# A change to a kernel

A Trainium2 kernel in Tile. Each change is traced through the code before it is run; then its result is given, and at the end why.

## The inputs

The reference program's inputs, by name, type and shape:

~~~text
x: float32 [32, 128, 128]
cond_1024: float32 [32, 128]
L0_cond_weight: float32 [128, 128]
L0_attn_W_qkv: float32 [128, 3072]
L0_attn_W_out: float32 [1024, 128]
L0_cond2_W_f: float32 [128, 128]
L0_cond2_b_f: float32 [128]
L0_cond2_W_i: float32 [128, 128]
L0_cond2_b_i: float32 [128]
L0_cond2_W_h: float32 [128, 128]
L0_cond2_b_h: float32 [128]
L0_ffn_cn_w1: float32 [128, 128]
L0_ffn_cn_b1: float32 [128]
L0_ffn_cn_w2: float32 [128, 64]
L0_ffn_cn_b2: float32 [64]
L0_ffn_cn_w3: float32 [64, 32]
L0_ffn_cn_b3: float32 [32]
L0_ffn_cn_w4: float32 [32, 1]
L0_ffn_cn_b4: float32 [1]
L0_ffn_gc_w1: float32 [128, 64]
L0_ffn_gc_b1: float32 [64]
L0_ffn_gc_w2: float32 [64, 32]
L0_ffn_gc_b2: float32 [32]
L0_ffn_gc_w3: float32 [32, 1]
L0_ffn_gc_b3: float32 [1]
L0_ffn_adaptive_range: float32 [1]
L1_cond_gate_w: float32 [384, 4]
L1_cond_gate_b: float32 [4]
L1_cond_time_w: float32 [128, 8]
L1_cond_time_b: float32 [8]
L1_cond_ew1: float32 [4, 128, 512]
L1_cond_eb1: float32 [4, 512]
L1_cond_ew2: float32 [4, 512, 128]
L1_cond_eb2: float32 [4, 128]
L1_cond_sw1: float32 [128, 512]
L1_cond_sb1: float32 [512]
L1_cond_sw2: float32 [512, 128]
L1_cond_sb2: float32 [128]
L1_attn_Wq: float32 [128, 128]
L1_attn_bq: float32 [128]
L1_attn_Wk: float32 [128, 128]
L1_attn_bk: float32 [128]
L1_attn_Wv: float32 [128, 128]
L1_attn_bv: float32 [128]
L1_attn_gamma: float32 [128]
L1_attn_beta: float32 [128]
L1_cond2_base_layer: float32 [128, 128]
L1_cond2_w1: float32 [128, 128]
L1_cond2_b1: float32 [128]
L1_cond2_w2: float32 [128, 2048]
L1_cond2_b2: float32 [2048]
L1_cond2_ln_g: float32 [128]
L1_cond2_ln_b: float32 [128]
L1_ffn_slot_init: float32 [64, 128]
L1_ffn_w1: float32 [256, 64]
L1_ffn_b1: float32 [64]
L1_ffn_w2: float32 [64, 64]
L1_ffn_b2: float32 [64]
L1_ffn_tau: float32 [1]
L1_ffn_Wih: float32 [384, 128]
L1_ffn_Whh: float32 [384, 128]
L1_ffn_bih: float32 [384]
L1_ffn_bhh: float32 [384]
L1_ffn_wq: float32 [128, 32]
L1_ffn_bq: float32 [32]
L1_ffn_wk: float32 [128, 32]
L1_ffn_bk: float32 [32]
L1_ffn_wv: float32 [128, 128]
L1_ffn_bv: float32 [128]
L1_ffn_ln_g: float32 [128]
L1_ffn_ln_b: float32 [128]
L1_ffn_wvp: float32 [128, 128]
L1_ffn_bvp: float32 [128]
L1_ffn_wo: float32 [128, 128]
L1_ffn_bo: float32 [128]
~~~

## The kernel

This version passes the check below. Parts that the changes do not touch are left out, as marked.

~~~python
import math
from contextlib import ExitStack
import numpy as np
import concourse.bacc as bacc
import concourse.bass as bass
import concourse.tile as tile
from concourse import mybir
from concourse.bass_utils import run_bass_kernel_spmd
F32 = mybir.dt.float32
BF16 = mybir.dt.bfloat16
U32 = mybir.dt.uint32
I32 = mybir.dt.int32
AF = mybir.ActivationFunctionType
ALU = mybir.AluOpType
AX = mybir.AxisListType
P = 128
B = 32
S = 128
D = 128
NT = B * S
CB = 4
CH = CB * S
NCH = NT // CH
NEG = -1e30
IMM = -3.0e38
LH = S // 3
def _rows(a):
    a = np.asarray(a)
    out = np.zeros((P, a.shape[1]), np.float32)
    out[: a.shape[0]] = a
    return out
def _col(v):
    v = np.asarray(v)
    return v.reshape(v.shape[0], 1)
def _rep(v, n=P):
    v = np.asarray(v).reshape(1, -1)
    return np.broadcast_to(v, (n, v.shape[1]))
def _const_causal():
    q, k = np.arange(P)[:, None], np.arange(P)[None, :]
    return np.where(k <= q, 0.0, NEG).astype(np.float32)
def _const_twist():
    t = np.zeros((P, P), np.float32)
    for j in range(P):
        t[(j + 64) % P, j] = 1.0 if j < 32 or j >= 96 else -1.0
    return t
def _const_headmask():
    p, j = np.arange(P)[:, None] % 32 // 8, np.arange(4)[None, :]
    return np.where(p == j, 1.0 / math.sqrt(8.0), 0.0).astype(np.float32)
def _const_rankmask():
    p, j = np.arange(P)[:, None] // 8, np.arange(16)[None, :]
    return (p == j).astype(np.float32)
def _const_reset():
    r = np.ones((P, CH), np.float32)
    r[:, ::S] = 0.0
    return r
def _const_before():
    e, j = np.arange(4)[:, None], np.arange(4)[None, :]
    return np.broadcast_to((j < e).astype(np.float32).reshape(1, 16), (2 * CB, 16))
EW = 512 + 512 + 4 + 1 + S
def _expert_rows(c):
    s = np.arange(S)
    tokens = np.ones((4, S), np.float32)
    tokens[1, (s >= LH) & (s < 2 * LH)] = 0.0
    tokens[2, s < LH] = 0.0
# ... lines 65 to 70 left out
    ]
    return np.concatenate(parts, axis=2).astype(np.float32).reshape(P, 4 * EW)
def _packs(i):
    g = lambda n: np.asarray(i[n])
# ... lines 75 to 78 left out
    base = [
        ("ident", np.eye(P, dtype=np.float32)),
        ("causal", _const_causal()),
        ("cond_w", g("L0_cond_weight")),
        ("condT", cond.T),
        ("cond", cond),
        ("ones", np.ones((P, P), np.float32)),
        ("hmask", _const_headmask()),
        ("umask", _const_rankmask()),
        ("eps8", np.full((P, 1), 1e-8, np.float32)),
        ("b_f", _col(g("L0_cond2_b_f"))),
        ("b_i", _col(g("L0_cond2_b_i"))),
        ("b_h", _col(g("L0_cond2_b_h"))),
        ("cn_b1", _col(n0("cn_b1"))),
        ("cn_b2", _col(np.tile(n0("cn_b2"), 2))),
        ("cn_b3", _col(np.tile(n0("cn_b3"), 2))),
# ... lines 95 to 109 left out
        ("f_b1", _col(np.tile(f("b1"), 2))),
# ... lines 111 to 123 left out
    mix = [
# ... lines 125 to 130 left out
        ("cn_w3", np.tile(n0("cn_w3"), (2, 1))),
        ("cn_w4", np.tile(np.broadcast_to(n0("cn_w4"), (32, P)), (2, 1))),
# ... lines 133 to 137 left out
    moe = [
        ("gate_w", c("gate_w").reshape(3, P, 4).transpose(1, 0, 2).reshape(P, 12)),
        ("time_w", c("time_w")),
        ("gate_b", _rep(c("gate_b"), 2 * CB)),
        ("time_b", _rep(c("time_b"), 2 * CB)),
        ("before", _const_before()),
        ("experts", _rep(np.arange(4, dtype=np.float32), 2 * CB)),
        ("row0", 4.0 * np.arange(P, dtype=np.float32)[:, None]),
        ("sw1", c("sw1")),
        ("sw2", c("sw2").reshape(4, P, D).transpose(1, 0, 2).reshape(P, 4 * D)),
    ]
    attn1 = [
        ("wq", g("L1_attn_Wq")),
        ("wk", g("L1_attn_Wk")),
        ("wv", g("L1_attn_Wv")),
        ("bv", _rep(g("L1_attn_bv"))),
        ("a_base", g("L1_cond2_base_layer")),
    ]
    lowr = [
        ("a_w1", g("L1_cond2_w1")),
        ("a_w2", g("L1_cond2_w2").reshape(P, 2, P, 8).transpose(0, 1, 3, 2).reshape(P, 16 * P)),
    ]
    ffn = [
        ("f_w1a", f("w1")[:D]),
        ("f_w1b", np.tile(f("w1")[D:], (1, 2))),
        ("f_w2", np.tile(f("w2"), (2, 1))),
        ("f_slotT", f("slot_init").T),
# ... lines 165 to 167 left out
        ("f_wk", f("wk")),
        ("f_wv", f("wv")),
        ("f_wvpT", f("wvp").T),
        ("f_wo", f("wo")),
        ("f_b2", _rep(f("b2"))),
        ("f_bv", _rep(f("bv"))),
        ("f_bo", _rep(f("bo"))),
    ]
    expert = [("expert", _expert_rows(c))]
    return {"expert": expert, "base": base, "attn0": attn0, "mix": mix, "moe": moe, "attn1": attn1, "ffn": ffn, "lowr": lowr}
class Staggered:
    def __init__(self, *lags):
        self.lags, self.items, self.t = lags, [], 0
    def push(self, *stages):
        self.items.append(stages)
        self._step()
    def _step(self):
        for k, lag in enumerate(self.lags):
            n = self.t - lag
            if 0 <= n < len(self.items) and k < len(self.items[n]) and self.items[n][k]:
                self.items[n][k]()
        self.t += 1
    def flush(self):
        for _ in range(max(self.lags)):
            self._step()
def program(ctx, tc, out, xT, packs, where):
    nc = tc.nc
    V, G, A, T = nc.vector, nc.gpsimd, nc.scalar, nc.tensor
    wpool = ctx.enter_context(tc.tile_pool(name="weights", bufs=1))
    psum = ctx.enter_context(tc.tile_pool(name="psum", bufs=8, space=bass.MemoryType.PSUM))
    small = ctx.enter_context(tc.tile_pool(name="small", bufs=1))
    loaded = {}
    def load(name, pool, eng):
        ap = packs[name]
        t = pool.tile([P, ap.shape[1]], F32, tag="w_" + name, name="w_" + name)
        n = ap.shape[1]
        step = 2048
        for c0 in range(0, n, step):
            c1 = min(n, c0 + step)
            eng.dma_start(t[:, c0:c1], ap[:, c0:c1])
        loaded[name] = t
    def w(name):
        pack, rows, c0, n = where[name]
        return loaded[pack][:rows, c0 : c0 + n]
    def ps():
        return psum.tile([P, 512], F32, tag="ps", name="ps")
    def mm(out_, lhsT, rhs, start=True, stop=True):
        T.matmul(out_, lhsT=lhsT, rhs=rhs, start=start, stop=stop)
    def inner(ap, n):
        return ap.unsqueeze(2).to_broadcast([ap.shape[0], ap.shape[1], n])
    def outer(ap, n):
        return ap.unsqueeze(1).to_broadcast([ap.shape[0], n, ap.shape[1]])
    def tt(eng, out_, a, b, op):
        eng.tensor_tensor(out_, a, b, op)
    X = wpool.tile([P, NT], F32, tag="X", name="X")
    load("base", wpool, nc.sync)
    for g in range(NCH):
        (nc.sync if g % 2 else nc.scalar).dma_start(X[:, bass.ts(g, CH)], xT[:, bass.ts(g, CH)])
    def col(g):
        return X[:, bass.ts(g, CH)]
    def b3(ap):
        return ap.rearrange("p (b s) -> p b s", s=S)
    ident = w("ident")
    ones = w("ones")
    causal = w("causal")
    condT = w("condT")
    def stile(shape, name):
        return small.tile(shape, F32, tag=name, name=name)
    def rstd_of(var, shape, name, eps):
        t = stile(shape, name)
        V.tensor_scalar(t, var, eps, None, ALU.add)
        A.activation(t, t, AF.Sqrt)
        V.reciprocal(t, t)
        return t
    ysT = stile([P, B], "ysT")
    V.tensor_scalar(ysT, condT, float(1.0 / np.sqrt(np.float32(D))), None, ALU.mult)
    ys2 = stile([P, B], "ys2")
    tt(V, ys2, ysT, ysT, ALU.mult)
# ... lines 246 to 258 left out
    p_ae = ps()
    T.transpose(p_ae[:, :B], ae, ident[:B, :B])
    V.tensor_scalar(aeT, p_ae[:, :B], w("a_ln_g"), w("a_ln_b"), ALU.mult, ALU.add)
    def act(*args, **kwargs):
        return tc.keep_in_program_order(A.activation(*args, **kwargs))
    silu_c = stile([P, B], "silu_c")
    mpool = ctx.enter_context(tc.tile_pool(name="mixs", bufs=2))
    with (
        tc.tile_pool(name="a0w", bufs=1) as aw,
        tc.tile_pool(name="a0", bufs=2) as pool,
    ):
# ... lines 270 to 276 left out
        ident16 = wpool.tile([P, P], BF16, tag="ident16", name="ident16")
        V.tensor_copy(ident16, ident)
        causal16 = aw.tile([P, P], BF16, tag="causal16", name="causal16")
        V.tensor_copy(causal16, causal)
        zeros = wpool.tile([P, S], F32, tag="zeros", name="zeros")
        G.memset(zeros, 0.0)
        def const(name, src, scale):
            t = stile([P, 1], name)
            V.tensor_scalar(t, src, scale, None, ALU.mult)
            return t
# ... lines 287 to 291 left out
        def modulated(g):
            bs = slice(g * CB, (g + 1) * CB)
            xs = pool.tile([P, CH], F32, tag="xs", name="xs", bufs=1)
            tt(G, b3(xs), b3(col(g)), inner(ysT[:, bs], S), ALU.mult)
            p = ps()
            mm(p, w("cond_w"), xs)
            hTs[g] = pool.tile([P, CH], F32, tag="hT", name="hT")
            tt(V, b3(hTs[g]), b3(p), inner(dT[:, bs], S), ALU.mult)
        def projections(h):
            g, u = h // 2, h % 2
            qks[h], vs[h] = {}, {}
            def qk(i):
                c0 = (4 * u + i // 2) * P + (i % 2) * 1024
                p = ps()
                mm(p, w_qkv[:, c0 : c0 + P], hTs[g])
                t = pool.tile([P, CH], F32, tag="qk", name="qk", bufs=16)
                act(t, p, AF.Copy, scale=1.0 if i % 2 else 0.125)
                qks[h][i] = t
            def vv(b):
                c0 = 2048 + u * 512
                p = ps()
                mm(p, hTs[g][:, bass.ts(b, S)], w_qkv[:, c0 : c0 + 512])
                t = pool.tile([P, 8, 64], F32, tag="v", name="v", bufs=8)
                act(t, p.rearrange("p (h d) -> p h d", d=64), AF.Copy)
                vs[h][b] = t
            return [lambda i=i: qk(i) for i in range(8)] + [lambda b=b: vv(b) for b in range(4)]
        def unit(h, b):
# ... lines 319 to 321 left out
            if b == 0:
                oTs[h] = pool.tile([P, 4, CH], F32, tag="oT", name="oT")
            def scores():
                two = [ps(), ps()]
                for par in range(2):
                    mm(two[par], ident16, outer(causal16, 4), stop=False)
                for i in range(4):
                    for par in range(2):
                        r = slice(64 * par, 64 * par + 64)
                        mm(two[par][:, bass.ts(i, S)], qks[h][2 * i][r, cs], qks[h][2 * i + 1][r, cs], start=False, stop=(i == 3))
                s = pool.tile([P, 8, S], F32, tag="s_sb", name="s_sb", bufs=5)
                nm = pool.tile([P, 8], F32, tag="s_max", name="s_max", bufs=5)
                for par in range(2):
                    V.tensor_reduce(nm[:, 4 * par : 4 * par + 4], b3(two[par]), AX.X, ALU.max, negate=True)
                    for i in range(4):
                        j = 4 * par + i
                        act(s[:, j], two[par][:, bass.ts(i, S)], AF.Exp, bias=nm[:, j : j + 1])
                sm = pool.tile([P, 8], F32, tag="s_sum", name="s_sum", bufs=5)
                V.tensor_reduce(sm, s, AX.X, ALU.add)
                V.reciprocal(sm, sm)
                tt(G, s, s, inner(sm, S), ALU.mult)
                at["s"] = s
            def turned():
                pT = pool.tile([P, 8, S], F32, tag="pT", name="pT", bufs=3)
                for par in range(2):
                    p = ps()
                    for i in range(4):
                        T.transpose(p[:, bass.ts(i, S)], at["s"][:, 4 * par + i, :], ident)
                    if par:
                        V.tensor_copy(pT[:, 4:8], b3(p))
                    else:
                        act(pT[:, 0:4], b3(p), AF.Copy)
                at["pT"] = pT
            def values():
                p = ps()
                for i in range(4):
                    for par in range(2):
                        mm(p[64 * par : 64 * par + 64, bass.ts(i, S)], vs[h][b][:, 2 * i + par, :], at["pT"][:, 4 * par + i, :])
                V.tensor_copy(oTs[h][:, :, cs], b3(p))
            def projected():
                u = h % 2
                p = ps()
                for m in range(4):
                    mm(p, w_out[:, bass.ts(4 * u + m, D)], oTs[h][:, m, :], start=(m == 0), stop=(m == 3))
                tt(V, col(g), col(g), p, ALU.add)
            return [scores, turned, values] + ([projected] if b == CB - 1 else [])
        Fs = {}
        def recurrence(g, three):
            bs = slice(g * CB, (g + 1) * CB)
            F = mpool.tile([P, CH], F32, tag="F", name="F", bufs=3)
            I, C, R = three
# ... lines 373 to 398 left out
        def twisted(g0, cyc):
# ... lines 400 to 403 left out
            def first():
                at["h1"] = []
                for g in gs:
                    p = ps()
                    mm(p, w("cn_w1"), Fs[g])
                    h1 = mpool.tile([P, CH], F32, tag="h1", name="h1")
                    act(h1, p, AF.Gelu, bias=w("cn_b1"))
                    at["h1"].append(h1)
                if cyc == 0:
                    gct = mpool.tile([P, nb], F32, tag="gct", name="gct")
# ... lines 414 to 418 left out
                    at["g1"] = mpool.tile([64, nb], F32, tag="g1", name="g1")
                    act(at["g1"], p[:64, :nb], AF.Gelu, bias=w("gc_b1"))
            def second():
                p = ps()
                for k in range(2):
                    mm(p[64 * k : 64 * k + 64], w("cn_w2"), at["h1"][k])
                at["h2"] = mpool.tile([P, CH], F32, tag="h2", name="h2", bufs=1)
                act(at["h2"], p, AF.Gelu, bias=w("cn_b2"))
                if cyc == 0:
                    p = ps()
                    mm(p[:32, :nb], w("gc_w2"), at["g1"])
                    at["g2"] = mpool.tile([32, nb], F32, tag="g2", name="g2")
                    act(at["g2"], p[:32, :nb], AF.Gelu, bias=w("gc_b2"))
            def third():
# ... lines 433 to 436 left out
                at["h3"] = mpool.tile([64, CH], F32, tag="h3", name="h3", bufs=1)
                act(at["h3"], p[:64], AF.Gelu, bias=w("cn_b3"))
                if cyc == 0:
                    p = ps()
                    mm(p[:, :nb], w("gc_w3"), at["g2"])
                    tg = mpool.tile([P, nb], F32, tag="tg", name="tg")
                    act(tg, p[:, :nb], AF.Tanh, bias=hb3, scale=0.5)
                    cBs[g0] = mpool.tile([P, nb], F32, tag="cB", name="cB")
                    V.tensor_scalar(cBs[g0], tg, ar7, 0.1, ALU.mult, ALU.add)
            def fourth():
# ... lines 447 to 450 left out
                for k, g in enumerate(gs):
                    th = mpool.tile([P, CH], F32, tag="th", name="th")
# ... lines 453 to 459 left out
                    if cyc == 2:
                        tt(G, col(g), col(g), Fs[g], ALU.add)
            return [first, second, third, fourth]
        picks = {}
        table = packs["expert"].rearrange("p (e c) -> (p e) c", e=4)
        def routed(g0):
            nb = 2 * CB
            bs = slice(g0 * CB, g0 * CB + nb)
            def rt(shape, name, dt=F32):
                return mpool.tile(shape, dt, tag="r_" + name, name="r_" + name, bufs=1)
            seg = rt([P, 3, nb], "seg")
            x3 = X[:, g0 * CH : (g0 + 2) * CH].rearrange("p (b s) -> p b s", s=S)
            for k, (s0, s1) in enumerate(((0, LH), (LH, 2 * LH), (2 * LH, S))):
                V.tensor_reduce(seg[:, k, :], x3[:, :, s0:s1], AX.X, ALU.add)
            agg = rt([P, 3, nb], "agg")
            tt(V, agg[:, 1, :], seg[:, 0, :], seg[:, 2, :], ALU.add)
# ... lines 476 to 489 left out
            gm = rt([nb, 1], "gm")
            V.tensor_reduce(gm, gl, AX.X, ALU.max)
            V.tensor_scalar(gl, gl, gm, None, ALU.subtract)
            yield
            act(gl, gl, AF.Exp)
            yield
            V.tensor_reduce(gm, gl, AX.X, ALU.add)
            V.reciprocal(gm, gm)
            V.tensor_scalar(gl, gl, gm, None, ALU.mult)
            gt = rt([nb, 4, 4], "gt")
            eq = rt([nb, 4, 4], "eq")
            tt(V, gt, outer(gl, 4), inner(gl, 4), ALU.is_gt)
            tt(V, eq, outer(gl, 4), inner(gl, 4), ALU.is_equal)
            tt(V, eq, eq, w("before").rearrange("p (e j) -> p e j", j=4), ALU.mult)
            tt(V, gt, gt, eq, ALU.add)
            rank = rt([nb, 4], "rank")
            V.tensor_reduce(rank, gt, AX.X, ALU.add)
            V.scalar_tensor_tensor(gl, rank, 1.5, gl, ALU.is_lt, ALU.mult)
            V.tensor_reduce(gm, gl, AX.X, ALU.add)
            V.tensor_scalar(gm, gm, 1e-8, None, ALU.add)
            V.reciprocal(gm, gm)
# ... lines 511 to 515 left out
            hotx = rt([nb, 2, 4], "hotx")
            tt(V, hotx, hot, outer(w("experts"), 2), ALU.mult)
            V.tensor_reduce(pick[:, 0:2], hotx, AX.X, ALU.add)
            tt(V, hotx, hot, outer(gl, 2), ALU.mult)
            V.tensor_reduce(pick[:, 2:4], hotx, AX.X, ALU.add)
            wd = rt([nb, 4, nb], "wd")
            tt(V, wd, inner(pick, nb), outer(ident[:nb, :nb], 4), ALU.mult)
            p = ps()
            mm(p[:, : 4 * nb], ones[:nb, :], wd.rearrange("p e b -> p (e b)"))
            rows = small.tile([P, 2, nb], U32, tag=f"rows{g0}", name="rows")
            V.tensor_scalar(rows, p[:, : 2 * nb].rearrange("p (r b) -> p r b", b=nb), w("row0"), None, ALU.add)
# ... lines 527 to 529 left out
        def prepared():
            p = ps()
            mm(p[:, :B], w("a_w1"), aeT)
            ah = stile([P, B], "ah")
            act(ah, p[:, :B], AF.Gelu, bias=w("a_b1"))
            p = ps()
            for k in range(16):
# ... lines 537 to 546 left out
            for k in range(2):
                T.transpose(
                    p[:, bass.ts(k, P)], xab[:, 1, 16 * k : 16 * k + 16, :].rearrange("p b r -> p (b r)"), ident
                )
            V.tensor_copy(xbT, p[:, :256].rearrange("p (k d) -> p k d", d=P))
            smean = stile([P, 1], "smean")
            V.tensor_reduce(smean, w("f_slotT"), AX.X, ALU.add)
            V.tensor_scalar(smean, smean, 1.0 / NS, None, ALU.mult)
            p = ps()
            mm(p[:, 0:1], w("f_w1b"), smean)
            tt(V, cb1, p[:, 0:1], w("f_b1"), ALU.add)
            V.tensor_scalar(itau, w("f_tau"), -1.0, None, ALU.mult)
            tt(V, itau, itau, w("f_tau"), ALU.max)
            V.tensor_scalar(itau, itau, 0.1, None, ALU.add)
            V.reciprocal(itau, itau)
            V.tensor_scalar(b2t, w("f_b2"), itau, None, ALU.mult)
            tt(V, bg, w("f_bih"), w("f_bhh"), ALU.add)
            V.tensor_scalar(bg, bg, 0.5, None, ALU.mult)
            p = ps()
            mm(p[:, :NS], w("f_whh")[:, 2 * P : 3 * P], w("f_slotT"))
            V.tensor_scalar(ghn, p[:, :NS], w("f_bhh")[:, 2:3], 0.5, ALU.add, ALU.mult)
            p = ps()
            mm(p[:, :P], w("f_wvpT"), w("f_wo"))
            V.tensor_copy(wvo, p[:, :P])
            bx = stile([P, P], "cw2")
            V.tensor_scalar(bx, ones, w("f_bvp"), None, ALU.mult)
            p = ps()
            mm(p[:, :P], bx, w("f_wo"))
            V.tensor_copy(bvo, p[:, :P])
        NS = 64
        xab = stile([P, 2, B, 8], "xab")
        xbT = stile([P, 2, P], "xbT")
        cb1 = stile([P, 1], "cb1")
        itau = stile([P, 1], "itau")
        b2t = stile([P, NS], "b2t")
        bg = stile([P, 3], "bg")
        ghn = stile([P, NS], "ghn")
        wvo = stile([P, P], "wvo")
        bvo = stile([P, P], "bvo")
        cBs = {}
        NH = 2 * NCH
        modulated(0)
        for piece in projections(0):
            piece()
        pipe = Staggered(0, 3, 4, 5)
        for h in range(NH + 1):
            pieces = []
# ... lines 594 to 597 left out
            for b in range(CB):
                if h < NH:
                    pipe.push(*unit(h, b))
                else:
                    pipe.push()
                if b == 0 and 3 <= h < NH and h % 2 == 1:
                    recurrence((h - 3) // 2, [pool.tile([P, CH], F32, tag="rec%d" % i, name="rec", bufs=1) for i in range(3)])
# ... lines 605 to 613 left out
                for i in range(4):
                    if work:
                        work[i]()
                    if i < 3 and pieces:
                        pieces[3 * b + i]()
        pipe.push()
    with tc.tile_pool(name="l1", bufs=1) as pool:
        hmask = w("hmask")
        V1 = []
        for i in range(2 * CB):
            v = pool.tile([P, 16, 32], F32, tag=f"v{i}", name="v1")
# ... lines 625 to 628 left out
        def experts(g):
            xm = XMs[g] = pool.tile([P, CH], F32, tag="xm", name="xm", bufs=3)
            rows, wB = picks[g - g % 2]
            at = {}
            def shared(k):
                p = ps()
                mm(p, w("sw1")[:, bass.ts(k, P)], col(g))
                hid = pool.tile([P, CH], F32, tag="he", name="hid", bufs=5)
                act(hid, p, AF.Gelu_apprx_tanh, bias=w("sb1")[:, k : k + 1])
                if k == 0:
                    at["p"] = ps()
                mm(at["p"], w("sw2")[:, bass.ts(k, D)], hid, start=(k == 0), stop=(k == 3))
                if k == 3:
                    act(xm, at["p"], AF.Identity, bias=w("sb2"))
            def chosen(i):
                b, r = i // 2, i % 2
                k = g % 2 * CB + b
                cs = bass.ts(b, S)
                if i % 4 == 0:
                    at["y"] = ps()
                y = at["y"][:, bass.ts(i % 4, S)]
                ew = pool.tile([P, EW], F32, tag="ew", name="ew", bufs=5)
                G.indirect_dma_start(ew, None, table, bass.IndirectOffsetOnAxis(ap=rows[:, r, k : k + 1], axis=0))
                p = ps()
                for j in range(4):
                    mm(p[:, bass.ts(j, S)], ew[:, bass.ts(j, P)], col(g)[:, cs])
                he = pool.tile([P, 4, S], F32, tag="he", name="he", bufs=5)
                for j in range(4):
                    act(he[:, j, :], p[:, bass.ts(j, S)], AF.Gelu_apprx_tanh, bias=ew[:, 1024 + j : 1025 + j])
                for j in range(4):
                    mm(y, ew[:, 512 + j * P : 512 + (j + 1) * P], he[:, j, :], start=(j == 0), stop=(j == 3))
                t = pool.tile([P, S], F32, tag="ye", name="ye", bufs=3)
                V.scalar_tensor_tensor(t, y, ew[:, 1028:1029], ew[:, 1029:EW], ALU.add, ALU.mult)
                V.scalar_tensor_tensor(xm[:, cs], t, wB[:, r, k : k + 1], xm[:, cs], ALU.mult, ALU.add)
            return [lambda k=k: shared(k) for k in range(4)] + [lambda i=i: chosen(i) for i in range(8)]
        def attention_inputs(g):
            xm = XMs[g]
            p = ps()
            mm(p, w("wq"), xm)
            qT = pool.tile([P, CH], F32, tag="qT", name="qT", bufs=2)
            act(qT, p, AF.Relu, bias=w("bq"))
            p = ps()
            mm(p, w("wk"), xm)
            kT = pool.tile([P, CH], F32, tag="kT", name="kT", bufs=2)
            act(kT, p, AF.Relu, bias=w("bk"))
            p = ps()
            for b in range(CB):
                mm(p[:, bass.ts(b, D)], xm[:, bass.ts(b, S)], w("wv"))
            vf = mpool.tile([P, CB, D], F32, tag="h3", name="vf", bufs=1)
            tt(V, vf, b3(p), outer(w("bv"), CB), ALU.add)
            for b in range(CB):
                act(V1[g % 2 * CB + b][:, :, 0:8], vf[:, b].rearrange("p (h d) -> p h d", d=8), AF.Relu)
            p = ps()
            mm(p, ones, xm)
            mask = mpool.tile([P, CB, S], F32, tag="h3", name="mask", bufs=1)
            V.tensor_scalar(mask, b3(p), 0.0, NEG, ALU.is_equal, ALU.mult)
            mask16 = pool.tile([P, CB, S], BF16, tag="mask16", name="mask16", bufs=2)
            tt(G, mask16, mask, outer(causal, CB), ALU.add)
            p = ps()
            for b in range(CB):
                mm(p[:, b : b + 1], xm[:, bass.ts(b, S)], ones[:, 0:1])
            qm = pool.tile([P, CB], F32, tag="qm", name="qm", bufs=2)
            V.tensor_scalar(qm, p[:, :CB], 0.0, None, ALU.not_equal)
            p = ps()
            for b in range(CB):
                T.transpose(p[:, bass.ts(b, S)], xm[:, bass.ts(b, S)], ident)
            R = Rs[g] = pool.tile([P, CB, D], F32, tag="R", name="R", bufs=2)
            act(R, b3(p), AF.Copy)
            MVs[g] = pool.tile([P, CB, 2], F32, tag="mv", name="mv", bufs=2)
            prep[g] = qT, kT, mask16, qm
        def attention(g, b):
            cs = bass.ts(b, S)
            qT, kT, mask16, qm = prep[g]
            at = {}
            def scores():
                km = pool.tile([P, 4, S], F32, tag="km", name="km")
                tt(G, km, outer(kT[:, cs], 4), inner(hmask, S), ALU.mult)
                four = [ps() for _ in range(4)]
                for hg in range(4):
                    mm(four[hg], ident16, outer(mask16[:, b], 4), stop=False)
                for hg in range(4):
                    r = slice(32 * hg, 32 * hg + 32)
                    mm(four[hg], qT[r, cs], km[r].rearrange("p j s -> p (j s)"), start=False)
                s = pool.tile([P, 16, S], F32, tag="s1", name="s1", bufs=2)
                nm = pool.tile([P, 16], F32, tag="s1max", name="s1max", bufs=2)
                for hg in range(4):
                    V.tensor_reduce(nm[:, bass.ts(hg, 4)], b3(four[hg]), AX.X, ALU.max, negate=True)
                    for j in range(4):
                        h = 4 * hg + j
                        act(s[:, h, :], four[hg][:, bass.ts(j, S)], AF.Exp, bias=nm[:, h : h + 1])
                at["s"] = s
            def turned():
                pT = pool.tile([P, 16, S], F32, tag="p1T", name="p1T", bufs=2)
                for hg in range(4):
                    p = ps()
                    for j in range(4):
                        T.transpose(p[:, bass.ts(j, S)], at["s"][:, 4 * hg + j, :], ident)
                    if hg % 2:
                        act(pT[:, bass.ts(hg, 4)], b3(p), AF.Copy)
                    else:
                        V.tensor_copy(pT[:, bass.ts(hg, 4)], b3(p))
                at["pT"] = pT
            def values():
                p = ps()
                for hg in range(4):
                    for j in range(4):
                        h = 4 * hg + j
                        mm(p[32 * j : 32 * j + 32, bass.ts(hg, S)], V1[g % 2 * CB + b][:, h, :], at["pT"][:, h, :])
                oS = mpool.tile([P, 4, S], F32, tag="th", name="oS")
                act(oS, b3(p), AF.Copy)
                at["o"] = oS
            def normed():
                p = ps()
                for hg in range(4):
                    T.transpose(p[:, bass.ts(hg, P)], at["o"][:, hg, :], ident)
                po = p.rearrange("p (h d) -> p h d", d=32)
                r = pool.tile([P, 16], F32, tag="rsum1", name="rsum1", bufs=2)
                V.reciprocal(r, po[:, :, 8])
                V.tensor_scalar(r, r, qm[:, b : b + 1], None, ALU.mult)
                o = pool.tile([P, 16, 8], F32, tag="o1", name="o1", bufs=2)
                tt(V, o, po[:, :, 0:8], inner(r, 8), ALU.mult)
                Rb = Rs[g][:, b, :]
                tt(G, Rb, Rb, o.rearrange("p h d -> p (h d)"), ALU.add)
                st = pool.tile([P, 6], F32, tag="st", name="st", bufs=2)
                V.bn_stats(st, Rb)
                V.bn_aggr(MVs[g][:, b, :], st)
            return scores, turned, values, normed
        def root_of(var, name, eps):
            shape = [P, var.shape[1]]
            v, y, t = (pool.tile(shape, F32, tag=name + k, name=name, bufs=2) for k in "vyt")
            V.tensor_scalar(v, var, eps, None, ALU.add)
            V.tensor_scalar(t.bitcast(I32), v.bitcast(I32), 1, None, ALU.arith_shift_right)
            V.tensor_scalar(y.bitcast(I32), t.bitcast(I32), -1.0, float(0x5F3759DF), ALU.mult, ALU.add)
            for _ in range(3):
                tt(V, t, y, y, ALU.mult)
                V.scalar_tensor_tensor(t, t, -0.5, v, ALU.mult, ALU.mult)
                V.scalar_tensor_tensor(y, t, 1.5, y, ALU.add, ALU.mult)
            return y
        XCs, XNs, HSs, ALs, SIs, RZs, SNs, TKs, Ys, ATs = ({} for _ in range(10))
        W4 = CB * NS
        def s4(ap):
            return ap.rearrange("p (b s) -> p b s", s=NS)
        def after_attention(g):
            R, mv = Rs[g], MVs[g]
            rs = root_of(mv[:, :, 1], "rs", 1e-8)
            nm = pool.tile([P, CB], F32, tag="nmr", name="nmr", bufs=2)
            V.scalar_tensor_tensor(nm, mv[:, :, 0], -1.0, rs, ALU.mult, ALU.mult)
            yield
            for b in range(CB):
                act(R[:, b, :], R[:, b, :], AF.Identity, scale=rs[:, b : b + 1], bias=nm[:, b : b + 1])
            yield
            p = ps()
            for b in range(CB):
                T.transpose(p[:, bass.ts(b, S)], R[:, b, :], ident)
            V.scalar_tensor_tensor(col(g), p, w("gamma"), col(g), ALU.mult, ALU.add)
            yield
            k = g // 4
            p = ps()
            mm(p, xab[:, 0, 16 * k : 16 * k + 16, :].rearrange("p b r -> p (b r)"), col(g))
            um = mpool.tile([P, CH], F32, tag="h1", name="um")
            u0 = CB * (g % 4)
            tt(V, b3(um), b3(p), inner(w("umask")[:, u0 : u0 + CB], S), ALU.mult)
            yield
            p = ps()
            mm(p, w("a_base"), col(g), stop=False)
            mm(p, xbT[:, k, :], um, start=False)
            xc = XCs[g] = mpool.tile([P, CH], F32, tag="F", name="xc", bufs=3)
            tt(V, xc, col(g), p, ALU.add)
            yield
            if g % 2 == 0:
                HSs[g // 2] = ps()
            e = slice(g % 2 * NS, g % 2 * NS + NS)
            mm(HSs[g // 2][e], w("f_w1a"), xc)
            xn = XNs[g] = pool.tile([P, CB, D + 1], F32, tag="xn", name="xn", bufs=2)
            G.memset(xn[:, :, D : D + 1], 1.0)
            p = ps()
            for b in range(CB):
                T.transpose(p[:, bass.ts(b, S)], xc[:, bass.ts(b, S)], ident)
            act(xn[:, :, 0:D], b3(p), AF.Copy)
        def hidden(r):
            p = HSs[r]
            HSs[r] = mpool.tile([P, CH], F32, tag="h2", name="hs", bufs=1)
            act(HSs[r], p, AF.Gelu, bias=cb1)
        def routes_top(g):
            e = slice(g % 2 * NS, g % 2 * NS + NS)
            hs = HSs[g // 2]
            p = ps()
            for b in range(CB):
                mm(p[:, bass.ts(b, NS)], hs[e, bass.ts(b, S)], w("f_w2")[e])
            lg = pool.tile([P, CB, NS], F32, tag="lg", name="lg", bufs=2)
            p3 = p[:, : CB * NS].rearrange("p (b s) -> p b s", s=NS)
            V.scalar_tensor_tensor(lg, p3, itau, outer(b2t, CB), ALU.mult, ALU.add)
            m8 = pool.tile([P, CB, 8], F32, tag="m8", name="m8", bufs=2)
            mr = pool.tile([P, CB, NS], F32, tag="mr", name="mr", bufs=2)
            ALs[g] = lg, mr
            for b in range(CB):
                V.max(m8[:, b, :], lg[:, b, :])
                V.match_replace(mr[:, b, :], m8[:, b, :], lg[:, b, :], IMM)
            tt(V, mr, mr, lg, ALU.not_equal)
            tt(V, lg, lg, m8[:, :, 0:1].to_broadcast([P, CB, NS]), ALU.subtract)
        def routes_exp(r):
            for g in (2 * r, 2 * r + 1):
                lg, mr = ALs[g]
                act(lg, lg, AF.Exp)
        def routes(g):
            lg, mr = ALs[g]
            tt(V, lg, lg, mr, ALU.mult)
            sm = pool.tile([P, CB], F32, tag="smr", name="smr")
            V.tensor_reduce(sm, lg, AX.X, ALU.add)
            V.reciprocal(sm, sm)
            al = pool.tile([P, CB, NS], F32, tag="al", name="al", bufs=2)
# ... lines 840 to 843 left out
            for q in range(2):
                for e in range(2):
                    b = 2 * q + e
                    mm(p[64 * e : 64 * e + 64, q * (D + 1) : (q + 1) * (D + 1)], al[:, b, :], xn[:, b, :])
            p3 = p[:, : 2 * (D + 1)].rearrange("p (q d) -> p q d", d=D + 1)
            rd = pool.tile([P, 2], F32, tag="rd", name="rd")
            V.tensor_scalar(rd, p3[:, :, D], 1e-8, None, ALU.add)
            V.reciprocal(rd, rd)
            si = pool.tile([P, 2, D], F32, tag="si", name="si")
            tt(V, si, p3[:, :, 0:D], inner(rd, D), ALU.mult)
            p = ps()
            for q in range(2):
                T.transpose(p[:, bass.ts(q, P)], al[:, 2 * q : 2 * q + 2, :].rearrange("p b s -> p (b s)"), ident)
            alT = ATs[g] = pool.tile([P, 2, S], F32, tag="alT", name="alT", bufs=2)
            act(alT, p[:, : 2 * S].rearrange("p (q s) -> p q s", s=S), AF.Copy)
            yield
            p = ps()
            for q in range(2):
                T.transpose(p[:, bass.ts(q, P)], si[:, q, :], ident)
            siT = SIs[g] = pool.tile([P, W4], F32, tag="siT", name="siT", bufs=2)
            act(siT, p[:, :W4], AF.Copy)
        def slots_new(g):
            siT = SIs[g]
            p = ps()
            for k in range(2):
                ks = bass.ts(k, P)
                mm(p[:, bass.ts(k, W4)], w("f_wih")[:, ks], siT, stop=False)
                mm(s4(p[:, bass.ts(k, W4)]), w("f_whh")[:, ks], outer(w("f_slotT"), CB), start=False)
            rz = pool.tile([P, 2, W4], F32, tag="rz", name="rz", bufs=2)
            r, z = rz[:, 0, :], rz[:, 1, :]
            for k in range(2):
                act(rz[:, k, :], p[:, bass.ts(k, W4)], AF.Tanh, bias=bg[:, k : k + 1], scale=0.5)
            p = ps()
            mm(p[:, :W4], w("f_wih")[:, 2 * P : 3 * P], siT)
            yield
            V.scalar_tensor_tensor(s4(r), s4(r), 1.0, outer(ghn, CB), ALU.add, ALU.mult)
            n = pool.tile([P, W4], F32, tag="n", name="n", bufs=2)
            V.scalar_tensor_tensor(n, p[:, :W4], w("f_bih")[:, 2:3], r, ALU.add, ALU.add)
            yield
            act(n, n, AF.Tanh)
            tt(V, s4(r), outer(w("f_slotT"), CB), s4(n), ALU.subtract)
            V.scalar_tensor_tensor(r, z, 1.0, r, ALU.add, ALU.mult)
            sn = SNs[g] = pool.tile([P, W4], F32, tag="sn", name="sn", bufs=2)
# ... lines 887 to 890 left out
            for k, (wt, bt) in enumerate((("f_wq", "f_bq"), ("f_wk", "f_bk"))):
                mm(p[:32, bass.ts(k, W4)], w(wt), sn)
                t = pool.tile([32, W4], F32, tag=wt, name="slot_qk")
                act(t, p[:32, bass.ts(k, W4)], AF.Identity, bias=w(bt))
                qk.append(t)
            p = ps()
            for b in range(CB):
                mm(p[:64, bass.ts(b, D)], sn[:, bass.ts(b, NS)], w("f_wv"))
            sv = pool.tile([64, CB, D], F32, tag="svs", name="svs", bufs=2)
            tt(V, sv, p[:64].rearrange("p (b d) -> p b d", d=D), outer(w("f_bv")[:64], CB), ALU.add)
            yield
            p = ps()
            for q in range(2):
                for e in range(2):
                    b = 2 * q + e
                    bs = bass.ts(b, NS)
                    mm(p[64 * e : 64 * e + 64, bass.ts(q, NS)], qk[0][:, bs], qk[1][:, bs])
            p3 = p[:, : 2 * NS].rearrange("p (q s) -> p q s", s=NS)
            m = pool.tile([P, 2], F32, tag="sl_max", name="sl_max", bufs=2)
            V.tensor_reduce(m, p3, AX.X, ALU.max)
            s = pool.tile([P, 2, NS], F32, tag="sl_s", name="sl_s", bufs=2)
            tt(V, s, p3, inner(m, NS), ALU.subtract)
            TKs[g] = s, m, sv
        def slots_exp(r):
            for g in (2 * r, 2 * r + 1):
                act(TKs[g][0], TKs[g][0], AF.Exp, scale=float(32 ** -0.5))
        def slots_told(g):
            s, m, sv = TKs[g]
            sn = SNs[g]
            V.tensor_reduce(m, s, AX.X, ALU.add)
            V.reciprocal(m, m)
            tt(V, s, s, inner(m, NS), ALU.mult)
            yield
            p = ps()
            for q in range(2):
                T.transpose(p[:64, bass.ts(q, P)], s[:, q, :], ident)
            pT = pool.tile([64, 2, P], F32, tag="sl_pT", name="sl_pT")
            act(pT, p[:64, : 2 * P].rearrange("p (q s) -> p q s", s=P), AF.Copy)
            yield
            p = ps()
            for q in range(2):
                qs = bass.ts(q, D)
                mm(p[:, qs], sn[:, bass.ts(q, P)], ident, stop=False)
                for e in range(2):
                    es = slice(64 * e, 64 * e + 64)
                    mm(p[es, qs], pT[:, q, es], sv[:, 2 * q + e, :], start=False)
            y = Ys[g] = pool.tile([P, 2, D], F32, tag="y", name="y", bufs=2)
            act(y, p[:, : 2 * D].rearrange("p (q d) -> p q d", d=D), AF.Copy)
            yield
            mv = pool.tile([P, 2, 2], F32, tag="ymv", name="ymv", bufs=2)
            for q in range(2):
                st = pool.tile([P, 6], F32, tag="st", name="st", bufs=2)
                V.bn_stats(st, y[:, q, :])
                V.bn_aggr(mv[:, q, :], st)
            rs = root_of(mv[:, :, 1], "rsy", 1e-5)
            for q in range(2):
                V.tensor_scalar(y[:, q, :], y[:, q, :], mv[:, q, 0:1], rs[:, q : q + 1], ALU.subtract, ALU.mult)
            yield
            p = ps()
            for q in range(2):
                T.transpose(p[:, bass.ts(q, P)], y[:, q, :], ident)
            yT = pool.tile([P, 2 * P], F32, tag="yT", name="yT")
            act(yT, p[:, : 2 * P], AF.Identity, scale=w("f_ln_g"), bias=w("f_ln_b"))
            yield
            p = ps()
            for q in range(2):
                mm(p[:, bass.ts(q, D)], yT[:, bass.ts(q, P)], wvo)
            sv = pool.tile([P, 2, D], F32, tag="sv", name="sv")
            tt(V, sv, p[:, : 2 * D].rearrange("p (q d) -> p q d", d=D), outer(bvo, 2), ALU.add)
            yield
            ot = mpool.tile([P, CB, D], F32, tag="h1", name="ot")
            two = [ps(), ps()]
            for q in range(2):
                for e in range(2):
                    es = slice(64 * e, 64 * e + 64)
                    mm(two[e][:, bass.ts(q, D)], ATs[g][es, q, :], sv[es, q, :], stop=False)
                    mm(two[e][:, bass.ts(q, D)], col(g)[:, bass.ts(2 * q + e, S)], ident, start=False)
            for e in range(2):
                o3 = ot.rearrange("p (q e) d -> p q e d", e=2)[:, :, e, :]
                tt(V, o3, two[e][:, : 2 * D].rearrange("p (q d) -> p q d", d=D), outer(w("f_bo"), 2), ALU.add)
            nc.sync.dma_start(out[g * CB : (g + 1) * CB].rearrange("b s d -> s b d"), ot)
        def beta_added(g):
            G.tensor_scalar(col(g), col(g), w("beta"), None, ALU.add)
        def last_recurrence():
            three = [pool.tile([P, CH], F32, tag=t, name="rec", bufs=2) for t in ("qT", "kT", "R")]
            recurrence(NCH - 1, three)
        TURN, NP = 24 + 2 * CB, NCH // 2
        END = TURN * NP
        plan = {}
        def at(i, f, *args):
            plan.setdefault(i, []).append((f, args))
        at(2, last_recurrence)
# ... lines 983 to 988 left out
        def twisted_steps(cyc):
            if cyc not in steps_of:
                steps_of[cyc] = twisted(NCH - 2, cyc)
            return steps_of[cyc]
        for r in range(NP):
            a, c = 2 * r, 2 * r + 1
            t = TURN * r
            at(t + 13, attention_inputs, a)
            at(t + 24, beta_added, a)
            at(t + 24, beta_added, c)
            t += TURN
            at(t + 0, after_attention, a)
            at(t + 3, after_attention, c)
            at(t + 10, hidden, r)
            at(t + 11, routes_top, a)
            at(t + 13, routes_top, c)
            at(t + 17, routes_exp, r)
            at(t + 18, routes, a)
            at(t + 19, routes, c)
            at(t + 22, slots_new, a)
            at(t + 23, slots_new, c)
            at(t + 28, slots_exp, r)
            t += TURN
            at(t + 0, slots_told, a)
            at(t + 1, slots_told, c)
        pipe = Staggered(0, 1, 2, 3)
        running = []
        for i in range(END + 2 * TURN):
            r, k = i // TURN, i % TURN
            if k == 0 and r < NP:
                pieces = experts(2 * r) + experts(2 * r + 1)
            if k < 24 and r < NP:
                pieces[k]()
            if k == 24 and r < NP:
                attention_inputs(2 * r + 1)
            if k < 3 and 1 <= r <= NP:
                pipe.push()
            for gen in list(running):
                if next(gen, gen) is gen:
                    running.remove(gen)
            for f, args in plan.get(i, []):
                gen = f(*args)
                if gen is not None and next(gen, gen) is not gen:
                    running.append(gen)
            if k >= 24 and r < NP:
                b = k - 24
                pipe.push(*attention(2 * r + b // CB, b % CB))
def build(inputs):
    nc = bacc.Bacc("TRN2", target_bir_lowering=False, num_devices=1)
    x = np.asarray(inputs["x"])
    arrays = {"in_xT": np.ascontiguousarray(x.transpose(2, 0, 1).reshape(D, NT))}
    where = {}
    for pack, parts in _packs(inputs).items():
        c0 = 0
        cols = []
        for name, a in parts:
            where[name] = (pack, a.shape[0], c0, a.shape[1])
            c0 += a.shape[1]
            cols.append(_rows(a))
        arrays["in_" + pack] = np.concatenate(cols, axis=1)
    args = {
        n: nc.dram_tensor(n, a.shape, mybir.dt.from_np(a.dtype), kind="ExternalInput").ap() for n, a in arrays.items()
    }
    out = nc.dram_tensor("out_x", (B, S, D), F32, kind="ExternalOutput").ap()
    with tile.TileContext(nc) as tc, ExitStack() as ctx:
        packs = {n[3:]: ap for n, ap in args.items() if n != "in_xT"}
        program(ctx, tc, out, args["in_xT"], packs, where)
    return nc, arrays
def kernel(**inputs):
    nc, arrays = build(inputs)
    r = run_bass_kernel_spmd(nc, [arrays], core_ids=[0])
    return r.results[0]["out_x"]
~~~

## The check

Each version is built for the chip and then run in the instruction-level simulator with its race detector on. The run must end, and the outputs must be finite and agree with the reference within bounds. A version can fail by a data race, a semaphore race, a deadlock, NaN or inf, wrong values, a read of memory that it has not written, or a refusal by the build. The simulator fills memory that was never written with NaN and refuses most reads of bytes that still belong to an earlier tile. Tile gives a tile its slot at its first write; tiles of one tag take their slots in the order in which the code first writes them, while other ready work may be reordered; a deadlock over slots is found when the kernel is built.

## Change 1, to the kernel above

~~~diff
--- before.py
+++ after.py
@@ -149,7 +149,7 @@
     attn1 = [
         ("wq", g("L1_attn_Wq")),
         ("wk", g("L1_attn_Wk")),
-        ("wv", g("L1_attn_Wv")),
+        ("wv", np.concatenate([g("L1_attn_Wv"), np.ones((P, 1), np.float32)], axis=1)),
         ("bv", _rep(g("L1_attn_bv"))),
         ("a_base", g("L1_cond2_base_layer")),
     ]
@@ -572,7 +572,7 @@
             V.tensor_scalar(bx, ones, w("f_bvp"), None, ALU.mult)
             p = ps()
             mm(p[:, :P], bx, w("f_wo"))
-            V.tensor_copy(bvo, p[:, :P])
+            tt(V, bvo, p[:, :P], w("f_bo"), ALU.add)
         NS = 64
         xab = stile([P, 2, B, 8], "xab")
         xbT = stile([P, 2, P], "xbT")
@@ -671,11 +671,15 @@
             mm(p, w("wk"), xm)
             kT = pool.tile([P, CH], F32, tag="kT", name="kT", bufs=2)
             act(kT, p, AF.Relu, bias=w("bk"))
-            p = ps()
-            for b in range(CB):
-                mm(p[:, bass.ts(b, D)], xm[:, bass.ts(b, S)], w("wv"))
             vf = mpool.tile([P, CB, D], F32, tag="h3", name="vf", bufs=1)
-            tt(V, vf, b3(p), outer(w("bv"), CB), ALU.add)
+            qm = pool.tile([P, CB], F32, tag="qm", name="qm", bufs=2)
+            for k in range(2):
+                p = ps()
+                p3 = p[:, : 2 * (D + 1)].rearrange("p (b d) -> p b d", d=D + 1)
+                for e in range(2):
+                    mm(p3[:, e], xm[:, bass.ts(2 * k + e, S)], w("wv"))
+                tt(V, vf[:, 2 * k : 2 * k + 2], p3[:, :, 0:D], outer(w("bv"), 2), ALU.add)
+                V.tensor_scalar(qm[:, 2 * k : 2 * k + 2], p3[:, :, D], 0.0, None, ALU.not_equal)
             for b in range(CB):
                 act(V1[g % 2 * CB + b][:, :, 0:8], vf[:, b].rearrange("p (h d) -> p h d", d=8), AF.Relu)
             p = ps()
@@ -684,11 +688,6 @@
             V.tensor_scalar(mask, b3(p), 0.0, NEG, ALU.is_equal, ALU.mult)
             mask16 = pool.tile([P, CB, S], BF16, tag="mask16", name="mask16", bufs=2)
             tt(G, mask16, mask, outer(causal, CB), ALU.add)
-            p = ps()
-            for b in range(CB):
-                mm(p[:, b : b + 1], xm[:, bass.ts(b, S)], ones[:, 0:1])
-            qm = pool.tile([P, CB], F32, tag="qm", name="qm", bufs=2)
-            V.tensor_scalar(qm, p[:, :CB], 0.0, None, ALU.not_equal)
             p = ps()
             for b in range(CB):
                 T.transpose(p[:, bass.ts(b, S)], xm[:, bass.ts(b, S)], ident)
@@ -703,19 +702,23 @@
             def scores():
                 km = pool.tile([P, 4, S], F32, tag="km", name="km")
                 tt(G, km, outer(kT[:, cs], 4), inner(hmask, S), ALU.mult)
-                four = [ps() for _ in range(4)]
-                for hg in range(4):
-                    mm(four[hg], ident16, outer(mask16[:, b], 4), stop=False)
-                for hg in range(4):
-                    r = slice(32 * hg, 32 * hg + 32)
-                    mm(four[hg], qT[r, cs], km[r].rearrange("p j s -> p (j s)"), start=False)
                 s = pool.tile([P, 16, S], F32, tag="s1", name="s1", bufs=2)
                 nm = pool.tile([P, 16], F32, tag="s1max", name="s1max", bufs=2)
-                for hg in range(4):
-                    V.tensor_reduce(nm[:, bass.ts(hg, 4)], b3(four[hg]), AX.X, ALU.max, negate=True)
-                    for j in range(4):
-                        h = 4 * hg + j
-                        act(s[:, h, :], four[hg][:, bass.ts(j, S)], AF.Exp, bias=nm[:, h : h + 1])
+                for half in range(2):
+                    two = [ps(), ps()]
+                    for k in range(2):
+                        mm(two[k], ident16, outer(mask16[:, b], 4), stop=False)
+                    for hg in range(4):
+                        r = slice(32 * hg, 32 * hg + 32)
+                        kh = km[r, 2 * half : 2 * half + 2].rearrange("p j s -> p (j s)")
+                        mm(two[hg // 2][:, bass.ts(hg % 2, 2 * S)], qT[r, cs], kh, start=False)
+                    for k in range(2):
+                        m4 = nm.rearrange("p (g f j) -> p g f j", f=2, j=2)[:, 2 * k : 2 * k + 2, half, :]
+                        s4_ = two[k].rearrange("p (g j s) -> p g j s", j=2, s=S)
+                        V.tensor_reduce(m4, s4_, AX.X, ALU.max, negate=True)
+                        for i in range(4):
+                            h = 4 * (2 * k + i // 2) + 2 * half + i % 2
+                            act(s[:, h, :], two[k][:, bass.ts(i, S)], AF.Exp, bias=nm[:, h : h + 1])
                 at["s"] = s
             def turned():
                 pT = pool.tile([P, 16, S], F32, tag="p1T", name="p1T", bufs=2)
@@ -949,6 +952,10 @@
             p = ps()
             for q in range(2):
                 T.transpose(p[:, bass.ts(q, P)], y[:, q, :], ident)
+            two = [ps(), ps()]
+            for q in range(2):
+                for e in range(2):
+                    mm(two[e][:, bass.ts(q, D)], col(g)[:, bass.ts(2 * q + e, S)], ident, stop=False)
             yT = pool.tile([P, 2 * P], F32, tag="yT", name="yT")
             act(yT, p[:, : 2 * P], AF.Identity, scale=w("f_ln_g"), bias=w("f_ln_b"))
             yield
@@ -959,15 +966,17 @@
             tt(V, sv, p[:, : 2 * D].rearrange("p (q d) -> p q d", d=D), outer(bvo, 2), ALU.add)
             yield
             ot = mpool.tile([P, CB, D], F32, tag="h1", name="ot")
-            two = [ps(), ps()]
             for q in range(2):
                 for e in range(2):
                     es = slice(64 * e, 64 * e + 64)
-                    mm(two[e][:, bass.ts(q, D)], ATs[g][es, q, :], sv[es, q, :], stop=False)
-                    mm(two[e][:, bass.ts(q, D)], col(g)[:, bass.ts(2 * q + e, S)], ident, start=False)
+                    mm(two[e][:, bass.ts(q, D)], ATs[g][es, q, :], sv[es, q, :], start=False)
             for e in range(2):
                 o3 = ot.rearrange("p (q e) d -> p q e d", e=2)[:, :, e, :]
-                tt(V, o3, two[e][:, : 2 * D].rearrange("p (q d) -> p q d", d=D), outer(w("f_bo"), 2), ALU.add)
+                t3 = two[e][:, : 2 * D].rearrange("p (q d) -> p q d", d=D)
+                if e:
+                    act(o3, t3, AF.Copy)
+                else:
+                    V.tensor_copy(o3, t3)
             nc.sync.dma_start(out[g * CB : (g + 1) * CB].rearrange("b s d -> s b d"), ot)
         def beta_added(g):
             G.tensor_scalar(col(g), col(g), w("beta"), None, ALU.add)
@@ -1008,9 +1017,8 @@
             at(t + 22, slots_new, a)
             at(t + 23, slots_new, c)
             at(t + 28, slots_exp, r)
-            t += TURN
-            at(t + 0, slots_told, a)
-            at(t + 1, slots_told, c)
+            at(t + 29, slots_told, a)
+            at(t + 30, slots_told, c)
         pipe = Staggered(0, 1, 2, 3)
         running = []
         for i in range(END + 2 * TURN):
~~~

### Trace

1. The hunks in order.
 - `attn1`: "wv" grows from 128 to 129 columns, the last all ones; "a_base" moves one column.
 - `prepared`: `bvo` now takes `w("f_bo")` in its evacuation.
 - `attention_inputs`, values: one `ps()` of 4×128 columns becomes two of 2×129; `qm` (tag "qm", bufs 2) is written there.
 - `attention_inputs`, old `qm` block: removed, one `ps()` less.
 - `scores`: four banks become two per half; mask matmul, score matmul, reduce and Exp indices change.
 - `slots_told`: `two` is opened two yields earlier; the residual matmuls come first; `f_bo` leaves the evacuation, which is split over ScalarE and VectorE.
 - Plan: `slots_told` moves from steps 0 and 1 of the next turn to 29 and 30 of the same one.

2. "wv". Both parts have 128 rows, and `where` takes the width from `a.shape[1]`, so `w("wv")` is [128, 129] and "a_base" follows its new offset. Offsets count fp32 elements, so the 4-byte alignment holds. The only printed use of "wv" is the changed matmul.

3. `bvo`. Does moving `f_bo` before the routing matmul change the result? It is then multiplied by the sum of `al` over slots. `routes` forms `sm` as the sum of `lg`, then its reciprocal; the line filling `al` is left out. With normalised weights the factor is 1. `f_bo` is `_rep(f("bo"))`, a [128, D] operand beside one PSUM operand, legal for VectorE. No fault is established here.

4. Values and `qm`. For k=0, e=0 writes columns 0-128 and e=1 columns 129-257 of one 512-column bank. Does the second start erase the first? It clears bits only, and nothing later accumulates there, so the data stays for both VectorE reads. Column 128 of each block is the row sum of `xm`, equal to the old product with `ones[:, 0:1]`. Both halves of `qm` and of `vf` are written before use by `normed` and the Relu.

5. `scores` indices. For half=0, hg=0: `kh` holds j=0,1 and goes to `two[0]` columns 0-255; hg=1 goes to 256-511; hg=2,3 fill `two[1]`. For half=1, k=1, i=3: h = 4·3+2+1 = 15, matching hg=3, j=3. `m4` selects g=2k..2k+1, f=half, so `nm` lands at 4·hg+2·half+j. All 16 entries are written before their Exp. The mask matmul covers all 512 columns with start, so each score matmul adds onto set bits.

6. `scores` banks. hg=0 reads rows 0-31 and hg=1 rows 32-63, and both write all 128 partitions of `two[0]`, in neighbouring instructions. Formerly `four[hg]` kept each row group in its own bank. Can this collide? The Trainium skill's PSUM page says different row tiles of one tiling mode writing one bank and quadrant at once raise a collision, and that software must keep them apart. Matmuls on distinct row groups can overlap. No wait or full-array instruction is written between them. This is a real hazard on the chip. Whether it is met depends on actual overlap and on the detector distinguishing two accesses on one engine's queue; the TensorE page says matmuls start and end in program order. The finding is a possible bank conflict.

7. Plan timing. For r=0, t=32, `slots_exp` runs at 60 and `slots_told(a)` at 61, later than it. Its yields give: pT at 62, y at 63, norm at 64, transposes and `two` at 65, sv at 66, output at 67. For c the output comes at 68. `SNs`, `ATs` and `TKs` of these g are written before 60 by the printed plan. The next `slots_new` and `routes` writes come at 82 and later. The last r=7 starts at 285 and ends by 292, below END + 2·TURN = 320.

8. Slots of "ps". At step 66 a and c hold two banks each, `experts` may hold `at["p"]` and the current product, and another generator one more: about seven. The next `HSs` allocation comes near step 69, after both outputs. Is there a circular wait? `sv` needs one bank while four are held, and the others release without needing `two`; the base already holds `HSs` across many allocations, so slots do not have to free in order. No cycle follows.

9. `slots_told`, opening `two`. The new loop issues `mm(two[e][:, bass.ts(q, D)], col(g)..., ident, stop=False)` with `start` left True. By hand for bank `two[0]`:
 - q=0, e=0: start clears the bank's bits, writes x of block 0 in columns 0-127, and sets those bits.
 - q=1, e=0: start clears the bits of the whole 2 KiB bank again on all four quadrants, writes columns 128-255, and sets only those bits.
 So columns 0-127 keep x as data with bits clear. `two[1]` has the same state after q=1, e=1.

10. Closing the groups. Later `mm(two[e][:, bass.ts(q, D)], ATs[g][es, q, :], sv[es, q, :], start=False)` runs. For q=0 it meets clear bits in columns 0-127. The skill's PSUM page states that such a matmul overwrites instead of adding. The routed term replaces x, so residual blocks b=0 and b=1 are lost; q=1 adds correctly. Before the change, each q's start was followed at once by its own start=False matmul, so the next start cleared only a finished group. Does anything set the bits between? Other `ps()` tiles occupy other banks while `two` is live, and VectorE and ScalarE do not touch the bits. The printed lines make the loss unconditional for every g.

11. Evacuation. `act(o3, t3, AF.Copy)` reads `two[1]` and `V.tensor_copy` reads `two[0]`: separate banks, and disjoint parts of `ot`. The DMA reads all of `ot` after both. The block itself is sound; it copies the damaged sums.

12. Weighing. The bank sharing of step 6 comes earlier in a run but depends on overlap and how it is detected. On the chip, the lost residual of steps 9 and 10 happens on every schedule, is finite, and removes x from half of the batches' outputs, far beyond rounding. The forecast is finite wrong values, with a PSUM conflict in `scores` as the rival.

Verdict before the run: it gives wrong values (chance of passing: 3 in 100).

### Result

The version failed with a data race.

~~~text
PsumBankConflict: PSUM bank conflict (core 0): PE WRITE(ps_5782) and the earlier PE WRITE(ps_5782) both use PSUM bank 1, partitions 0-31, and nothing orders them: the earlier instruction is PE instruction #2422 and engine PE is only synchronized with PE instructions through #2403. PSUM collision: two Tensor Engine matmuls from different row tiles (stationary operands at SBUF partitions 0 and 32, tiling mode 32x128) write the same PSUM bank quadrant (partitions 0-127 and 0-127) without ordering. The PE array runs different row tiles of one tiling mode concurrently; on trn2 this is NRT error 1004 (PSUM_COLLISION) at 4 or more fp32 columns per matmul and silently wrong sums at 1-2 columns.
Prior Instruction I-5786 :  PE Matmult out=[dt.float32@ps_5782_set:[[512, 128], [1, 256]]] in=[dt.float32@km_5778_set:[[512, 32], [1, 256]], dt.float32@qT_5459_set:[[512, 32], [1, 128]]] start_tensor_calc=False stop_tensor_calc=True tile_size=(32, 128) tile_position=(0, 0) 
Current Instruction I-5787 :  PE Matmult out=[dt.float32@ps_5782_set+256:[[512, 128], [1, 256]]] in=[dt.float32@km_5778_set+16384:[[512, 32], [1, 256]], dt.float32@qT_5459_set+16384:[[512, 32], [1, 128]]] start_tensor_calc=False stop_tensor_calc=True tile_size=(32, 128) tile_position=(32, 0)  update:S[PE_49]+=4
~~~

## Trying a fix

Step 6 found it: I-5786 (hg=0, partition 0) and I-5787 (hg=1, partition 32) write ps_5782, bank 1. One row tile per bank is needed; pairing hg by half keeps two banks. Steps 9 and 10 found the second start, so only q=0 may start.

~~~diff
--- before.py
+++ after.py
@@ -709,15 +709,14 @@
                     for k in range(2):
                         mm(two[k], ident16, outer(mask16[:, b], 4), stop=False)
-                    for hg in range(4):
+                    for k in range(2):
+                        hg = 2 * half + k
                         r = slice(32 * hg, 32 * hg + 32)
-                        kh = km[r, 2 * half : 2 * half + 2].rearrange("p j s -> p (j s)")
-                        mm(two[hg // 2][:, bass.ts(hg % 2, 2 * S)], qT[r, cs], kh, start=False)
+                        mm(two[k], qT[r, cs], km[r].rearrange("p j s -> p (j s)"), start=False)
                     for k in range(2):
-                        m4 = nm.rearrange("p (g f j) -> p g f j", f=2, j=2)[:, 2 * k : 2 * k + 2, half, :]
-                        s4_ = two[k].rearrange("p (g j s) -> p g j s", j=2, s=S)
-                        V.tensor_reduce(m4, s4_, AX.X, ALU.max, negate=True)
-                        for i in range(4):
-                            h = 4 * (2 * k + i // 2) + 2 * half + i % 2
-                            act(s[:, h, :], two[k][:, bass.ts(i, S)], AF.Exp, bias=nm[:, h : h + 1])
+                        hg = 2 * half + k
+                        V.tensor_reduce(nm[:, bass.ts(hg, 4)], b3(two[k]), AX.X, ALU.max, negate=True)
+                        for j in range(4):
+                            h = 4 * hg + j
+                            act(s[:, h, :], two[k][:, bass.ts(j, S)], AF.Exp, bias=nm[:, h : h + 1])
                 at["s"] = s
             def turned():
@@ -956,5 +955,5 @@
             for q in range(2):
                 for e in range(2):
-                    mm(two[e][:, bass.ts(q, D)], col(g)[:, bass.ts(2 * q + e, S)], ident, stop=False)
+                    mm(two[e][:, bass.ts(q, D)], col(g)[:, bass.ts(2 * q + e, S)], ident, start=(q == 0), stop=False)
             yT = pool.tile([P, 2 * P], F32, tag="yT", name="yT")
             act(yT, p[:, : 2 * P], AF.Identity, scale=w("f_ln_g"), bias=w("f_ln_b"))
~~~

Each score bank now receives one row group, and both halves together fill all 16 heads. In slots_told the q=1 residual finds clear bits and overwrites, leaving q=0's bits set, so all four routed products add. The risks are the order of the two residual matmuls, which have equal inputs, the slots held by two across yields (about seven of eight by recount), and the left-out normalisation of al. A pass is likely. Chance of passing: 85 in 100.

The patched version stopped with an error in the simulator.

~~~text
RuntimeError: I-8270: start=False matmul into ps_8184 outside an open accumulation group in that PSUM bank (none started, already stopped, or the data belongs to another group): missing start=True?
~~~

### A second try, on top of the first

The PsumBankConflict of change 1 is gone; the first try's second edit fell short. The message names a start=False matmul, I-8270, into ps_8184 and gives three possible reasons. If numbers follow code order, as I-5786 after ps_5782 suggests, ps_8184 is two[0], the residual matmuls lie near 8186 to 8189, and I-8270 is likely a closing matmul with ATs. Those closings keep the default stop=True: q=0 stops the group in its bank, then q=1 adds with start=False after the stop. The change set this off by opening both q early. This repair keeps one group per bank from the first write to the last. As in unit's scores, one start covers all 256 columns, here with zeros, and only the last closing, q=1, stops.

~~~diff
--- before.py
+++ after.py
@@ -953,7 +953,9 @@
                 T.transpose(p[:, bass.ts(q, P)], y[:, q, :], ident)
             two = [ps(), ps()]
+            for e in range(2):
+                mm(two[e][:, : 2 * D], ident, outer(zeros, 2), stop=False)
             for q in range(2):
                 for e in range(2):
-                    mm(two[e][:, bass.ts(q, D)], col(g)[:, bass.ts(2 * q + e, S)], ident, start=(q == 0), stop=False)
+                    mm(two[e][:, bass.ts(q, D)], col(g)[:, bass.ts(2 * q + e, S)], ident, start=False, stop=False)
             yT = pool.tile([P, 2 * P], F32, tag="yT", name="yT")
             act(yT, p[:, : 2 * P], AF.Identity, scale=w("f_ln_g"), bias=w("f_ln_b"))
@@ -969,5 +971,5 @@
                 for e in range(2):
                     es = slice(64 * e, 64 * e + 64)
-                    mm(two[e][:, bass.ts(q, D)], ATs[g][es, q, :], sv[es, q, :], start=False)
+                    mm(two[e][:, bass.ts(q, D)], ATs[g][es, q, :], sv[es, q, :], start=False, stop=(q == 1))
             for e in range(2):
                 o3 = ot.rearrange("p (q e) d -> p q e d", e=2)[:, :, e, :]
~~~

Each bank now has one start over 256 columns, two residual adds, and two routed adds, of which only the second stops, so no start=False matmul lies outside an open group. Adding to zero leaves the sums unchanged. The risks are that left-out lines rewrite zeros, that the group rule differs from the reading taken here, and a fault further on that the stop concealed. Slot use does not grow. Chance of passing: 90 in 100.

The patched version passed the check.

The pass confirms that the patched version meets the check, which was not a chip run. Both faults that the trace found are cured: each row tile has its own bank, and one start per bank precedes the residual matmuls. The second try changed the opener and the stop together, so its reading by instruction numbers is unproven. By the PSUM page the first try's residual edit already gave right sums on the chip: q=0 alone cleared the bits, and the q=1 residual overwrote where they were clear. The moved stop of the second try only meets the simulator's group rule. One row tile per bank is one cure, not the only one: ordering the two row tiles by a wait would also meet the rule. The two residual matmuls of a bank do not have equal inputs: they read different blocks of `col(g)`. The score split by heads is given up, and two zero matmuls are added for each `g`.

## Why change 1 failed

The deciding rule is in the first message and in the Trainium skill's PSUM page: different row tiles of one tiling mode must not write one bank and quadrant without ordering, and separate columns do not help. The passing kernel was protected because each `hg` wrote its own `four[hg]`.

The second fault comes under more than one rule. By the same page a start clears the written-bits of the whole bank in the quadrants written, so a second start before the first columns are closed turns their next add into an overwrite. The simulator also refuses a start=False matmul of this kernel's `mm` outside an open accumulation group. The old order was safe because each q's start was followed by its own closing matmul before the next start.

A chip would be harmed by the bank sharing too: the page reports error 1004 as measured at 4 or more columns, and each matmul here has 256 (this kernel not run there). The page gives the stop flag no observable effect on hardware, so the changed stop answers the simulator's rule alone.

The trace in hindsight. Step 6 found the pair, but closed it as "a possible bank conflict" that "depends on actual overlap", leaning on program order of matmuls. Program order on one queue is no ordering between row tiles of one tiling mode. The first `attention` call is planned at i = 24, before `slots_told` at 61, so step 12 ranked the conflict wrongly under the lost residual.

The fault of steps 9 and 10 follows from the zero-region rule, but no run showed the lost values: the first version stopped earlier, and the first try had already removed the second start. That try was refused over the accumulation group, a rule that no step of the trace weighs. The patched version starts each bank once, over all 256 columns, and stops it at q=1.

Step 7 miscounts. NCH is 8 and NP is 4, so the last r is 3; `slots_told` starts at 157 and 158, the outputs come at 163 and 164, and the loop ends at 192, not 320.

To carry over. When a change packs matmuls whose operands start at different 32-row groups into fewer PSUM banks, check that no two row tiles of one tiling mode write one bank and quadrant without a wait or an explicit drain between them; disjoint columns and issue order do not protect them. When it opens several sums in disjoint columns of one bank early, let only the first matmul into the bank start; for the simulator's group rule, also keep the group open until the last matmul.
